# A change to a kernel

A Trainium2 kernel in raw Bass. Each change is traced through the code before it is run; then its result is given, and at the end why.

## The inputs

From the reference program:

~~~python
kernel_name = 'mk_conv_preact_d2_conv_nchw16_2b50f6'
~~~

The reference program's inputs, by name, type and shape:

~~~text
x: float32 [32, 16, 256, 256]
L0_conv_weight: float32 [4, 16, 16, 3, 3]
L0_conv_attn_w1: float32 [4, 16]
L0_conv_attn_b1: float32 [4]
L0_conv_attn_w2: float32 [4, 4]
L0_conv_attn_b2: float32 [4]
L1_conv_ty: float32 [1, 256]
L1_conv_tx: float32 [1, 256]
L1_conv_weights_pole1: complex64 [16, 16, 4]
L1_conv_weights_pole2: complex64 [16, 16, 4]
L1_conv_weights_residue: complex64 [16, 16, 4, 4]
~~~

## The kernel

This version passes the check below. Parts that the changes do not touch are left out, as marked.

~~~python
from contextlib import ExitStack
import numpy as np
import concourse.bass as bass
from concourse import mybir
B, C, H, W = 32, 16, 256, 256
KE = 4
HID = C // 4
NG = 8
M = 4
P = 128
PIX = H * W
EPS = 1e-5
NPAR = KE + 7
PI2 = 6.283185307179586
RI, RO = 8, 6
NJ = -(-H // RO)
NO = RO * C
XP = W + 2
JB = 5
CHUNK = 8
CHUNKS = [(a, min(a + CHUNK, NJ)) for a in range(0, NJ, CHUNK)]
F32 = mybir.dt.float32
# ... lines 23 to 28 stand in the diff
CONST = {}
_at = 0
for _name, _width in (
# ... lines 32 to 38 stand in the diff
NCONST = _at
ORDERED = np.r_[np.arange(0, 128, 2), np.arange(1, 128, 2)]
def wave(k, interleaved):
    half, r = k // 128, k % 128
    if interleaved:
        return ORDERED[64 * half + r // 2], r % 2
    return ORDERED[64 * half + r % 64], r // 64
def basis(interleaved):
    n = np.arange(128)
    fwd = np.zeros((256, 128))
    inv = np.zeros((256, 128))
    for k in range(256):
        a, s = wave(k, interleaved)
        if a == 0:
            fwd[k], weight = np.cos(np.pi * s * n), 1 / 256
        else:
            fwd[k], weight = (np.cos, np.sin)[s](2 * np.pi * ((a * n) % 256) / 256), 2 / 256
        inv[k] = fwd[k] * weight
    return fwd, inv
def constants():
    t = np.zeros((P, NCONST))
    def put(name, value):
        a, b = CONST[name]
        t[:, a:b] = np.asarray(value).reshape(P, b - a)
    p = np.arange(P)
# ... lines 64 to 67 left out
    for name, inv in (("inv_y", iy), ("inv_x", ix)):
        put(name, inv.reshape(2, P, P).transpose(1, 0, 2))
    ci, co = p // 8, p % 16
    put("group_mean", (ci[:, None] // 2 == co[None] // 2) / 16)
    put("chan_mean", (ci[:, None] == co[None]) / 8)
    put("ones", np.ones((P, P)))
    put("sign", np.diag(np.where(p < 64, 1.0, -1.0)))
    put("swap", p[:, None] == (p[None] + 64) % 128)
    put("same16", p[:, None] % 16 == np.arange(16)[None])
    put("group8", ci[:, None] // 2 == np.arange(8)[None])
    put("ident", np.eye(P))
    dy = p // 16
    put("taps", (dy[:, None, None] - np.arange(RO)[None, :, None] == np.arange(3)[None, None]))
    put("centre", (dy[:, None, None] == np.arange(RO)[None, :, None] + 1) & (co[:, None, None] == np.arange(16)[None, None]))
    put("edge", np.stack([dy != 0, dy <= H - RO * (NJ - 1)], 1))
    put("half", np.stack([p < 64, p >= 64], 1))
    put("phase", np.stack([np.where(p < 64, 0.25, 0.5), np.where(p < 64, 0.25, 0.0)], 1))
    for name, inter in (("freq_y", True), ("freq_x", False)):
        v = np.zeros((P, 2, 4))
        for t_ in range(2):
            for q in range(P):
                a, s = wave(t_ * P + q, inter)
                wp = a if a else -128 * s
                wm = -a if a else -128 * s
                v[q, t_] = (wp, wm, (0.5 if a == 0 else 1.0 - s), (0.0 if a == 0 else float(s)))
        put(name, v)
# ... lines 94 to 99 stand in the diff
    def __init__(self, eng, sem, per=None):
        self.eng, self.sem, self.base, self.n, self.per = eng, sem, 0, 0, per
    def sample(self, n):
        if self.per is None:
            raise ValueError("per")
        self.base, self.n = n * self.per, 0
    def link(self, ins):
        self.n += 1
        ins.then_inc(self.sem, 1)
        self.eng.wait_ge(self.sem, self.base + self.n)
    def close(self):
        assert self.n == self.per, (self.n, self.per)
RING = 3
SPAN = 2
assert 5 * SPAN == B // RING
class PoleScratch:
    def __init__(self, nc, ctx):
        new = lambda name, shape: ctx.enter_context(nc.sbuf_tensor(name, shape, F32))
# ... lines 118 to 120 left out
        self.sums = new("pole_sums", [P, 2048])[:]
    def rec(self, k):
        return self.recs[k % 2][:].rearrange("p s n -> p (s n)")
def pole_parts(eng, link, table, pole):
    src = table[:, 1].rearrange("p i n -> p (i n)").rearrange("p (i k m c) -> p i k m c", i=C, k=C, m=M)
    view = lambda t: t[:].rearrange("p (i m k) -> p i k m", i=C, m=M)
# ... lines 127 to 154 left out
def statistics_phase(nc, io, keep, const):
    with ExitStack() as ctx:
        ring = [ctx.enter_context(nc.sbuf_tensor(f"x_in{r}", [P, PIX * C // P], F32)) for r in range(RING)]
        stats = ctx.enter_context(nc.sbuf_tensor("stats0", [P, 16, 6], F32))
# ... lines 159 to 174 left out
        psG = ctx.enter_context(nc.psum_tensor("psG", [P, 512], F32))
        psH = ctx.enter_context(nc.psum_tensor("psH", [P, 512], F32))
        psL = ctx.enter_context(nc.psum_tensor("psL", [P, 512], F32))
        psA = ctx.enter_context(nc.psum_tensor("psA", [P, 512], F32))
        sem = lambda name: ctx.enter_context(nc.semaphore(name))
        const_in, small_in, x_in, x_used = sem("const_in"), sem("small_in"), [sem(f"x_in_{r}") for r in range(RING)], sem("x_used")
        top = ctx.enter_context(nc.sbuf_tensor("top", [P, 6], F32))
        top_own, top_all = sem("top_own"), sem("top_all")
        chain, sums, grouped, rooted, pooled_ok, hid_raw, hid_ok, logits, shifted, expd, att_ok, att_all, params = (
            sem(s) for s in ("chain0", "sums", "grouped", "rooted", "pooled_ok", "hid_raw", "hid_ok", "logits", "shifted", "expd", "att_ok", "att_all", "params_ok"))
        tables = (keep["tab_y"], keep["tab_x"])
        pole = PoleScratch(nc, ctx)
        tyx, w0, om = (ctx.enter_context(nc.sbuf_tensor(a, b, F32)) for a, b in (("tyx", [P, 2, 2]), ("w0", [P, 2]), ("om", [P, 2, 4])))
        t_in, lam_in, om_ok, below, above, pool_chain = (sem(x) for x in ("t_in", "lam_in", "om_ok", "below", "above", "pool_chain"))
        block = ctx.enter_context(nc.Block())
        @block.sync
        def _(sp):
            sp.dma_start(tyx[:, 0], io["ty"][0:1, 0:2].broadcast_to([P, 2])).then_inc(t_in, 16)
            sp.dma_start(tyx[:, 1], io["tx"][0:1, 0:2].broadcast_to([P, 2])).then_inc(t_in, 16)
            sp.dma_start(const[:], io["const"]).then_inc(const_in, 16)
            for axis in range(2):
                flat = io[("p1", "p2")[axis]].rearrange("i k m c -> (i k m c)").rearrange("(o n) -> o n", o=1)
                sp.dma_start(tables[axis][:, 1].rearrange("p i n -> p (i n)"), flat.broadcast_to([P, 2048])).then_inc(lam_in, 16)
            xs = io["x"].rearrange("b c (q h) w -> b (c q) (h w)", q=8)
            def load(b, r):
                sp.dma_start(ring[r][:], xs[bass.ds(b, 1)].rearrange("o p n -> (o p) n")).then_inc(x_in[r], 16)
# ... lines 201 to 206 left out
            src = io["cw"].rearrange("k o i y x -> i (k o) (y x)")
            for dy in range(RI):
                sp.dma_start(keep["cw"][dy * C:(dy + 1) * C], src).then_inc(small_in, 16)
# ... lines 210 to 219 left out
        def _(dve):
# ... lines 221 to 227 left out
            for ax, name in enumerate(("freq_y", "freq_x")):
                fr = cst(const, name).rearrange("p (t f) -> p t f", t=2)[:, :, 0:2]
                dve.tensor_scalar(om[:, ax].rearrange("p (t f) -> p t f", t=2), fr, w0[:, ax:ax + 1], None, ALU.mult).then_inc(om_ok, 1)
            stat_sem = Chain(dve, sums, 16 + 1)
            def sample(b, r):
# ... lines 233 to 236 left out
                ins = dve.bn_stats(stats[:, 15, :], ring[r][:, 15 * 512:16 * 512])
                stat_sem.link(ins)
# ... lines 239 to 241 left out
                dve.tensor_copy(mv[:, :, bass.ds(b, 1)], mv_one[:].rearrange("p (a o) -> p a o", o=1)).then_inc(x_used, 1)
            for k in range(5):
# ... lines 244 to 247 left out
                if k < 4:
                    dve.wait_ge(below, k + 1)
                    dve.reciprocal(pole.rec(k), pole.rec(k)).then_inc(above, 1)
# ... lines 251 to 258 left out
            dve.tensor_tensor(spread[:], mv[:, 0].rearrange("p (b o) -> p b o", o=1).broadcast_to([P, B, NG]),
                              g8.rearrange("p (o g) -> p o g", o=1).broadcast_to([P, B, NG]), ALU.mult).then_inc(grouped, 1)
# ... lines 261 to 264 left out
            dve.tensor_scalar(gstat[:, 1], gstat[:, 1], EPS, None, ALU.add).then_inc(shifted, 1)
# ... lines 266 to 287 left out
            dve.tensor_scalar(hid[0:HID, :], psH[0:HID, 0:B], b1[:, 0:1], 0.0, ALU.add, ALU.max).then_inc(hid_ok, 1)
# ... lines 289 to 291 left out
            dve.tensor_scalar(att[:], att[:], att_1[:, 0:1], None, ALU.subtract).then_inc(shifted, 1)
# ... lines 293 to 297 left out
            dve.tensor_tensor(att_d[:], att[:].rearrange("p (o k) -> p o k", o=1).broadcast_to([B, B, KE]),
                              ident.rearrange("p (b o) -> p b o", o=1).broadcast_to([B, B, KE]), ALU.mult).then_inc(att_ok, 1)
# ... lines 300 to 314 left out
            dve.tensor_reduce(top[:, 3:4], top[:, 0:3], AX.X, ALU.max).then_inc(top_own, 1)
# ... lines 316 to 340 left out
        def _(pool):
# ... lines 342 to 360 left out
            nc.gpsimd.partition_all_reduce(top[:, 4:5], top[:, 3:4], P, bass.bass_isa.ReduceOp.max).then_inc(top_all, 1)
# ... lines 362 to 403 left out
def wave_phase(nc, io, keep, const):
    with ExitStack() as ctx:
        sb = lambda name, shape: ctx.enter_context(nc.sbuf_tensor(name, shape, F32))
        Xs = [ctx.enter_context(nc.sbuf_tensor(f"X{r}", [P, NJ, XP], F16)) for r in range(2)]
        raw_x = sb("raw_x", [P, 2, CHUNK, W])
        U = [sb(f"U{r}", [P, 8192]) for r in range(2)]
# ... lines 410 to 417 left out
        part = sb("part", [P, 4, 2 * P])
# ... lines 419 to 426 left out
        psV = ctx.enter_context(nc.psum_tensor("psV", [P, 2, 2, 512], F32))
        psC = ctx.enter_context(nc.psum_tensor("psC", [P, 2, 512], F32))
        psM = ctx.enter_context(nc.psum_tensor("psM", [P, 512], F32))
        psS = ctx.enter_context(nc.psum_tensor("psS", [P, 512], F32))
        sem = lambda name: ctx.enter_context(nc.semaphore(name))
        table_in = sem("table_in")
        cleared = sem("x_cleared")
        x_in = [sem(f"xc_in{c}") for c in range(len(CHUNKS))]
        high_ok, x_clear, wm_ok = sem("high_ok"), sem("x_clear"), sem("wm_ok")
        values, z_sum, half_ok = sem("values"), sem("z_sum"), sem("half_ok")
        normed, weights = sem("normed"), sem("weights")
        v_filled, v_emptied, c_filled, c_emptied = sem("v_filled"), sem("v_emptied"), sem("c_filled"), sem("c_emptied")
        chain, own, mean_ok = sem("chain1"), sem("own1"), sem("mean_ok")
        part_stats, stat_sum, var_ok, rooted, scale_ok, z_fixed = (sem(s) for s in ("part_stats", "stat_sum", "var_ok", "rooted1", "scale_ok", "z_fixed"))
        m_filled, m_used, g_ok, r_done, rr_ok, rr_stored, c_stored = (sem(s) for s in ("m_filled", "m_used", "g_ok", "r_done", "rr_ok", "rr_stored", "c_stored"))
# ... lines 442 to 450 left out
        def _(sp):
# ... lines 452 to 458 left out
            def load(n, first, end):
                for c, (j0, j1) in list(enumerate(CHUNKS))[first:end]:
                    sp.wait_ge(normed, len(CHUNKS) * n + c + 1)
                    for dy in range(RI):
# ... lines 463 to 465 left out
                        src = sample_of(io["x"], n)[:, :, row:row + RO * (b - a - 1) + 1:RO, :].rearrange("o c j w -> (o c) j w")
# ... lines 467 to 485 left out
        def _(dve):
# ... lines 487 to 495 left out
            def take_values(n):
                dve.tensor_copy(cur[:].rearrange("p (o v) -> p o v", o=1), keep["params"][:, bass.ds(n, 1), :]).then_inc(values, 1)
            def prepare(n):
                lk = c2.link
                dve.wait_ge(values, n + 1)
                flat = lambda k: keep["wt"][:, k].rearrange("p x y o -> p (x y o)")
# ... lines 502 to 508 left out
                dve.tensor_tensor(ws[1][:], wb[:], ws[0][:], ALU.subtract).then_inc(weights, 1)
            def body(n, s, last):
# ... lines 511 to 513 left out
                Y, Z = Yv(s), Zv(s)
                def wave_x(g):
# ... lines 516 to 520 left out
                    for h, op in enumerate((ALU.add, ALU.subtract)):
                        out = Z[:, h, 2 * g:2 * g + 2].rearrange("p i k -> p (i k)")
                        ins = dve.tensor_tensor(out, psV[:, slot, 0], halves[:, slot], op)
                        if h == 0:
                            ins.then_inc(z_sum, 1)
                        else:
                            ins.then_inc(v_emptied, 1)
                def take_mean(g):
                    dve.wait_ge(z_sum, NG * n + g + 1)
                    z0 = Z[:, 0, 2 * g:2 * g + 2, 0]
                    dve.tensor_scalar(z0, z0, sm[:, 4, g:g + 1], None, ALU.add).then_inc(z_fixed, 1)
                for q, (j0, j1) in enumerate(GROUPS):
# ... lines 533 to 537 left out
                    for h, op in enumerate((ALU.add, ALU.subtract)):
                        ins = dve.tensor_tensor(Y[:, h, :, RO * j0:RO * j0 + rows].rearrange("p o y -> p y o"),
                                                psV[:, slot, 0, 0:rows * C].rearrange("p (y o) -> p y o", o=C),
                                                halves[:, slot, 0:rows * C].rearrange("p (y o) -> p y o", o=C), op)
                    ins.then_inc(v_emptied, 1)
                    dve.wait_ge(v_emptied, PAIRS * n + 2 + q + 1)
                    for h in range(2):
                        for g in range(NG):
                            ins = dve.bn_stats(st[:, g, h, q], Y[:, h, 2 * g:2 * g + 2, RO * j0:RO * j0 + rows])
# ... lines 547 to 551 left out
                sv = st[:].rearrange("p g h q (e v) -> p (g h) (q e) v", e=2)
# ... lines 553 to 560 left out
                dve.tensor_tensor(mvx[:, 1], s2[:, :, 0], s2[:, :, 1], ALU.add).then_inc(part_stats, 1)
# ... lines 562 to 569 left out
                dve.tensor_scalar(sm[:, 3], sm[:, 3], EPS, None, ALU.add).then_inc(var_ok, 1)
# ... lines 571 to 593 left out
                for q in range(4):
                    dve.wait_ge(m_filled, 4 * n + q + 1)
                    mm = psM[:].rearrange("p (i c n) -> p i c n", i=4, c=2)
                    for comp in range(2):
                        wv = Wm[:, comp, 4 * q:4 * q + 4].rearrange("p i (o n) -> p i o n", o=1).broadcast_to([P, 4, 2, 64])
                        ins = dve.tensor_tensor(prod[:, comp].rearrange("p i (c n) -> p i c n", c=2), mm, wv, ALU.mult)
                        if comp:
                            ins.then_inc(m_used, 1)
# ... lines 602 to 608 left out
                dve.scalar_tensor_tensor(out=Gx[:, 0:64], in0=Fr1, scalar=-1.0, in1=Fi0, op0=ALU.mult, op1=ALU.subtract).then_inc(g_ok, 1)
# ... lines 610 to 620 left out
        def _(pool):
            def rest(n, c):
                j0, j1 = CHUNKS[c]
                pool.wait_ge(high_ok, len(CHUNKS) * n + c + 1)
                pool.tensor_tensor(Xs[1][:, j0:j1, 1:W + 1], raw_x[:, c % 2, 0:j1 - j0], Xs[0][:, j0:j1, 1:W + 1], ALU.subtract).then_inc(normed, 1)
# ... lines 626 to 629 left out
            pool.wait_ge(table_in, 16 * 2 * M * M)
            for comp in range(2):
                pool.tensor_tensor(Wm[:, comp].rearrange("p i (m k) -> p (i m) k", m=M),
                                   wraw[:, :, comp:comp + 1].broadcast_to([P, C * M, 16]),
                                   cst(const, "same16").rearrange("p (o k) -> p o k", o=1).broadcast_to([P, C * M, 16]), ALU.mult).then_inc(wm_ok, 1)
# ... lines 635 to 640 left out
        def _(pe):
# ... lines 642 to 646 left out
            def body(n, s, last):
                Y, Z, Cc = Yv(s), Zv(s), Cv(s)
                pe.wait_ge(weights, n + 1)
                for q, (j0, j1) in enumerate(GROUPS):
                    pe.wait_ge(v_emptied, PAIRS * n + q + 1)
                    for h in range(2):
                        out = psV[:, (s + q) % 2, h]
                        for j in range(j0, j1):
                            if h == 0 and any(j == a for a, _b in CHUNKS):
                                pe.wait_ge(normed, 2 + len(CHUNKS) * n + chunk_of(j) + 1)
                            for t, (xr, wr) in enumerate((x, w) for x, w in ((0, 0), (0, 1), (1, 0))):
                                for dx in range(3):
                                    mm = pe.matmul(out[:, (j - j0) * NO:(j - j0 + 1) * NO], Xs[xr][:, j, h * P + dx:h * P + dx + P],
                                                   ws[wr][:, dx], start=(t + dx == 0), stop=(t + dx == 4))
                    mm.then_inc(v_filled, 1)
                    if q == NGR // 2 - 1:
                        pole_result(n)
                for kind, g, h in ORDER:
                    if kind == "wave_x":
# ... lines 666 to 669 left out
                        for yh in range(2):
                            for i in range(2):
                                for half in range(2):
                                    a = 256 * i + P * half
                                    mm = pe.matmul(psV[:, (s + q) % 2, yh, a:a + P], Y[:, half, 2 * g + i, yh * P:(yh + 1) * P],
                                                   dft_x[:, half], start=True, stop=True)
                        mm.then_inc(v_filled, 1)
# ... lines 677 to 688 left out
                    elif kind == "pole_y":
# ... lines 690 to 692 left out
                        for i in range(2):
                            for tx in range(2):
                                for t in range(2):
                                    mm = pe.matmul(psC[:, f % 2, 256 * i + P * tx:256 * i + P * (tx + 1)],
                                                   Cc[:, t, 2 * g + i, tx * P:(tx + 1) * P], tab_y[:, t, 2 * g + i], start=(t == 0), stop=(t == 1))
                        mm.then_inc(c_filled, 1)
                    else:
# ... lines 700 to 702 left out
                        for i in range(2):
                            for tx in range(2):
                                mm = pe.matmul(psM[:, 256 * (g % 2) + P * i:256 * (g % 2) + P * (i + 1)],
                                               tab_x[:, tx, 2 * g + i], Eb[:, g % 2, i, tx], start=(tx == 0), stop=(tx == 1))
                        if g % 2:
                            mm.then_inc(m_filled, 1)
# ... lines 709 to 712 left out
        def _(act):
            act.activation(mean128[:], cst(const, "ones"), ACT.Identity, scale=0.25 / PIX).then_inc(mean_ok, 1)
            act.sem_inc(c_emptied, 2)
            act.sem_inc(c_stored, 32)
            def norm(n, c, part):
# ... lines 718 to 727 left out
                for a, b, edge in spans:
                    v = raw_x[:, c % 2, a - j0:b - j0]
                    k = KE + 1 + edge
                    ins = act.activation(v if part else Xs[0][:, a:b, 1:W + 1], v, ACT.Identity,
                                         bias=cur[:, k + 3:k + 4], scale=cur[:, k:k + 1])
                if part:
                    ins.then_inc(high_ok, 1)
# ... lines 735 to 738 left out
            def half(n, s, q, width):
                act.wait_ge(v_filled, PAIRS * n + q + 1)
                act.activation(halves[:, (s + q) % 2, 0:width], psV[:, (s + q) % 2, 1, 0:width], ACT.Identity).then_inc(half_ok, 1)
            def body(n, s, last):
# ... lines 743 to 747 left out
                for kind, g, h in ORDER:
# ... lines 749 to 762 left out
                    if kind == "wave_y":
                        act.activation(dst, psC[:, f % 2], ACT.Identity, scale=r2[:, g:g + 1]).then_inc(c_emptied, 1)
# ... lines 765 to 775 left out
KG = 8
NGRP = 256 // KG
UB = 32
NU = P // UB
HEADS = 8
PAD = 32
def pole_sums(dve, link, const, axis, w0, rw, lam, s, even, odd, swapped):
    n = C * 129
    t = [x[:, 0:n] for x in s]
    v = lambda x: x.rearrange("p (k b) -> p k b", k=C)
    ramp = cst(const, "ramp").rearrange("p (s b) -> p s b", s=2)
    link(dve.tensor_scalar(rw[:], ramp, w0[:, axis:axis + 1], None, ALU.mult))
    re = lam[:, :, 0:1].broadcast_to([P, C, 129])
    im = lam[:, :, 1:2].broadcast_to([P, C, 129])
    for sign in range(2):
        num, rec = t[2 * sign], t[2 * sign + 1]
        w = rw[:, sign:sign + 1, :].broadcast_to([P, C, 129])
        link(dve.tensor_tensor(v(num), im, w, ALU.subtract))
        link(dve.tensor_tensor(rec, num, num, ALU.mult))
        link(dve.tensor_tensor(v(t[4]), re, re, ALU.mult))
        link(dve.tensor_tensor(rec, rec, t[4], ALU.add))
        link(dve.reciprocal(rec, rec))
        link(dve.tensor_tensor(num, num, rec, ALU.mult))
    m0, m1 = cst(const, "half")[:, 0:1], cst(const, "half")[:, 1:2]
    for out, op in ((even, ALU.add), (odd, ALU.subtract)):
        link(dve.tensor_tensor(t[4], t[1], t[3], op))
        link(dve.tensor_tensor(v(t[4]), v(t[4]), re, ALU.mult))
        link(dve.tensor_tensor(t[5], t[0], t[2], op))
        if swapped and out is odd:
            link(dve.tensor_scalar(t[4], t[4], m1, None, ALU.mult))
            link(dve.scalar_tensor_tensor(out=out, in0=t[5], scalar=m0, in1=t[4], op0=ALU.mult, op1=ALU.subtract))
        elif swapped:
            link(dve.tensor_scalar(t[5], t[5], m1, None, ALU.mult))
            link(dve.tensor_tensor(t[5], t[5], v_mask(dve, link, t[4], m0), ALU.add))
            link(dve.tensor_scalar(out, t[5], -1.0, None, ALU.mult))
        else:
            link(dve.tensor_scalar(t[4], t[4], m0, None, ALU.mult))
            link(dve.scalar_tensor_tensor(out=out, in0=t[5], scalar=m1, in1=t[4], op0=ALU.mult, op1=ALU.subtract))
def v_mask(dve, link, t, m):
    link(dve.tensor_scalar(t, t, m, None, ALU.mult))
    return t
def mixing_phase(nc, io, keep):
    with ExitStack() as ctx:
        sb = lambda name, shape: ctx.enter_context(nc.sbuf_tensor(name, shape, F32))
        Dp = [sb(f"D{r}", [P, B * 256 + 192]) for r in range(2)]
# ... lines 821 to 830 stand in the diff
                return D[s].rearrange("p n (h c b) -> p h b c n", h=2, c=2)[:, u // 2, UB * (u % 2) + b0:UB * (u % 2) + b0 + n]
# ... lines 832 to 844 stand in the diff
        const_in, tin, chain, rows_ok, t_filled, t_ok, s_clear = (sem(x) for x in ("const_in2", "tin2", "chain2", "rows_ok", "t_filled", "t_ok", "s_clear"))
# ... lines 846 to 851 stand in the diff
        scratch = [Dp[r][:, 2100 * k:2100 * k + 2100] for r in range(2) for k in range(3)]
        n129 = C * 129
        Be, Bo = flat(S[0], 0, n129), flat(S[0], n129, n129)
# ... lines 855 to 860 stand in the diff
            sp.dma_start(tyx[:, 0], io["ty"][0:1, 0:2].broadcast_to([P, 2])).then_inc(tin, 16)
            sp.dma_start(tyx[:, 1], io["tx"][0:1, 0:2].broadcast_to([P, 2])).then_inc(tin, 16)
            wqv = wq.rearrange("p (k m c) -> p k m c", k=C, m=M)
            for c in range(2):
                for p in range(M):
                    a = c * 64 + p * 16
                    for r, name in enumerate(("p1", "p2")):
                        sp.dma_start(lam[r][a:a + 16], io[name][:, :, p, :]).then_inc(tin, 16)
                    for m in range(M):
                        sp.dma_start(wqv[a:a + 16, :, m], io["res"][:, :, m, p]).then_inc(tin, 16)
            sp.wait_ge(stdp_ok, 1)
            src = io["coef"].rearrange("b (g r) i l -> g (r i) b l", r=KG)
            def load(g, s):
                sp.dma_start(D[s], src[bass.ds(g, 1)].rearrange("o p b l -> (o p) b l")).then_inc(d_in[s], 16)
            load(0, 0)
            load(1, 1)
            def body(g, s, more):
                sp.wait_ge(m_emptied, 4 + 4 * NU * (g + 1))
                sp.dma_start(src[bass.ds(g, 1)].rearrange("o p b l -> (o p) b l"), D[s]).then_inc(d_stored, 16)
# ... lines 880 to 882 left out
            with sp.Fori(0, NGRP - 3, 2) as it:
                for s in range(2):
                    body(it + s, s, True)
            for s in range(2):
                body(NGRP - 2 + s, s, False)
        def empty_straight(eng, copy, U, s, f, quads, done):
            sign, h = f // 2, f % 2
            eng.wait_ge(s_filled, 4 * U + f + 1)
            Sv = S[s][:].rearrange("p b q n -> p (b q) n")
            for a in quads:
                col = 32 * a + 16 * sign + 8 * h
                ins = copy(Sv[32 * a:32 * a + 32, :, col:col + 8], psG[32 * a:32 * a + 32, f].rearrange("p (k n) -> p n k", k=8))
            ins.then_inc(done, 1)
        @block.vector
        def _(dve):
            link = Chain(dve, chain).link
            dve.wait_ge(const_in, 16)
            dve.wait_ge(tin, 16 * (2 + 2 * M * (2 + M)))
            link(dve.tensor_tensor(w0[:], tyx[:, :, 1], tyx[:, :, 0], ALU.subtract))
# ... lines 902 to 908 stand in the diff
            link(dve.scalar_tensor_tensor(out=xs[0], in0=wr, scalar=m0, in1=xs[2], op0=ALU.mult, op1=ALU.subtract))
            link(dve.tensor_scalar(xs[2], wr, m1, None, ALU.mult))
# ... lines 911 to 947 stand in the diff
                empty_straight(dve, dve.tensor_copy, U, s, 3, (0, 1, 2, 3), s_dve)
            band(0)
            dve.sem_inc(s_dve, 2)
# ... lines 951 to 965 stand in the diff
        @block.scalar
        def _(act):
            act.wait_ge(const_in, 16)
            act.activation(minus[:], c_("half")[:, 0:1], ACT.Identity, bias=c_("minus_one"), scale=0.0).then_inc(minus_ok, 1)
            for k in range(C):
                act.wait_ge(t_filled, k + 1)
                b = psG[:, k % 4]
                act.activation(T[:, k, :, 0], b[:, 0:P], ACT.Identity, scale=0.25)
                act.activation(T[:, k, :, 1], b[:, 256:256 + P], ACT.Identity, scale=0.25).then_inc(minus_ok, 1)
                act.wait_ge(minus_ok, k + 2)
                act.activation(T[:, k, 0:1, 1], b[:, P:P + 1], ACT.Identity, scale=0.25).then_inc(t_ok, 1)
            act.sem_inc(s_act, 3)
            def empty(U, s):
                copy = lambda out, in_: act.activation(out, in_, ACT.Identity)
                empty_straight(act, copy, U, s, 0, (0, 1, 2, 3), s_act)
                empty_straight(act, copy, U, s, 1, (0, 1, 2, 3), s_act)
                empty_straight(act, copy, U, s, 2, (0, 1), s_act)
            act.wait_ge(s_clear, 1)
            empty(0, 0)
            def body(g, s, last):
                for u in range(NU):
                    if not (last and u == NU - 1):
                        empty(g * NU + u + 1, (u + 1) % 2)
            for_samples(act, body)
# ... lines 990 to 995 stand in the diff
                U = g * NU + u
                v = columns(s, u, 0, UB)
                if u == 0:
                    pool.wait_ge(d_in[s], 8 * (g - s) + 16)
                pool.wait_ge(mixed, 4 * U + 4)
                pool.tensor_tensor(R[u % 2][:, :, 0], v[:, :, 1], minus[:, 0:1].rearrange("p (o n) -> p o n", o=1).broadcast_to([P, UB, B]), ALU.mult)
                pool.tensor_copy(R[u % 2][:, :, 1], v[:, :, 0]).then_inc(turned, 1)
            turn(0, 0, 0)
            def body(g, s, last):
                for u in range(NU):
                    U = g * NU + u
                    pool.wait_ge(m_emptied, 4 * U + 4)
                    pool.tensor_tensor(raw[:], columns(s, u, 0, UB), stdp[:].rearrange("p (a o n) -> p a o n", a=1, o=1).broadcast_to([P, UB, 2, B]),
                                       ALU.mult).then_inc(raw_ok, 1)
                    if u < NU - 1:
                        turn(g, u + 1, s)
                    elif not last:
                        turn(g + 1, 0, 1 - s)
            for_samples(pool, body)
        @block.tensor
        def _(pe):
            pe.wait_ge(rows_ok, 1)
            for k in range(C):
                if k >= 4:
                    pe.wait_ge(t_ok, k - 3)
                pe.matmul(psG[:, k % 4, 0:129], lhs[0][:, P * k:P * (k + 1)], Be[:, 129 * k:129 * (k + 1)], start=True, stop=True)
                pe.matmul(psG[:, k % 4, 256:256 + P], lhs[1][:, P * k:P * (k + 1)], Bo[:, 129 * k:129 * k + P], start=True, stop=True).then_inc(t_filled, 1)
            pe.wait_ge(t_ok, C)
            def coefficients(g, u):
                U = g * NU + u
                if u == 0:
                    pe.wait_ge(bd_ok, g + 1)
                for f in range(4):
                    if f < 3:
                        pe.wait_ge(s_act, 3 * U + f + 1)
                    if f > 1:
# ... lines 1032 to 1040 stand in the diff
                for u in range(NU):
                    U = g * NU + u
                    turns = R[u % 2][:].rearrange("p b c n -> p (b c n)")
                    if u < NU - 1:
                        coefficients(g, u + 1)
                    elif not last:
                        coefficients(g + 1, 0)
                    pe.wait_ge(s_act, 3 * U + 6)
                    pe.wait_ge(s_dve, 2 * U + 4)
                    pe.wait_ge(turned, U + 1)
                    for f in range(4):
                        pe.wait_ge(m_emptied, 4 * U + f + 1)
                        for h in range(HEADS):
                            b = HEADS * f + h
                            if u == 0 and b == 0:
                                own = columns(s, 0, 0, 1)[:, 0]
                                pe.matmul(psX[:, f, 0:B], S[0][:, 0, 0], own[:, 0], start=True, stop=True)
                                mm = pe.matmul(psX[:, f, B:2 * B], S[0][:, 0, 1], own[:, 1], start=True, stop=True)
                                continue
                            full = h < HEADS - 1
                            wide = 64 + (PAD if full else 0)
                            out = psX[:, f, 64 * h:64 * h + wide]
                            straight = columns(s, u, b, 1, 3) if full else columns(s, u, b, 1)[:, 0]
                            pe.matmul(out, S[u % 2][:, b, 0], straight, start=True, stop=False)
                            mm = pe.matmul(out, S[u % 2][:, b, 1], turns[:, 64 * b:64 * b + wide], start=False, stop=True)
                        mm.then_inc(mixed, 1)
            for_samples(pe, body)
def inverse_phase(nc, io, keep):
    with ExitStack() as ctx:
        sb = lambda name, shape: ctx.enter_context(nc.sbuf_tensor(name, shape, F32))
        G = [sb(f"G{r}", [P, 2, C, 256]) for r in range(2)]
# ... lines 1072 to 1078 left out
        lam = [sb(f"lamE{r}", [P, C, 2]) for r in range(2)]
# ... lines 1080 to 1082 left out
        psA = ctx.enter_context(nc.psum_tensor("psA3", [P, 4, 512], F32))
        psB = ctx.enter_context(nc.psum_tensor("psB3", [P, 2, 512], F32))
        sem = lambda name: ctx.enter_context(nc.semaphore(name))
        tin, chain, own, arg_ok, fun_ok, e_ok = (sem(x) for x in ("tin3", "chain3", "own3", "arg_ok", "fun_ok", "e_ok"))
        g_in = [ctx.enter_context(nc.semaphore(f"g_in{r}")) for r in range(2)]
        stored = [ctx.enter_context(nc.semaphore(f"stored{q}")) for q in range(4)]
        ha_ok, hb_ok, t_filled, t_emptied, a_filled, a_emptied, b_filled, b_emptied = (sem(x) for x in ("ha_ok", "hb_ok", "t3_filled", "t3_emptied", "a_filled", "a_emptied", "b_filled", "b_emptied"))
        block = ctx.enter_context(nc.Block())
        TF = C * W // 512
        flat = lambda t: t[:].rearrange("p a b c -> p (a b c)")
        scr = [flat(G[0])[:, 0:4096], flat(G[0])[:, 4096:8192], flat(G[1])[:, 0:4096], flat(G[1])[:, 4096:8192]]
        @block.sync
        def _(sp):
# ... lines 1096 to 1099 left out
            sp.dma_start(tt[:, 0], io["ty"].broadcast_to([P, 256])).then_inc(tin, 16)
            sp.dma_start(tt[:, 1], io["tx"].broadcast_to([P, 256])).then_inc(tin, 16)
            for c in range(2):
                for p in range(M):
                    r0 = c * 64 + p * 16
                    for r, name in enumerate(("p1", "p2")):
                        sp.dma_start(lam[r][r0:r0 + 16], io[name][:, :, p, :]).then_inc(tin, 16)
            sp.wait_ge(e_ok, 2)
            def load(n, s):
                src = sample_of(io["coef"], n).rearrange("o (t p) i k -> (o t) p (i k)", t=2)
                for t in range(2):
                    sp.dma_start(G[s][:, t].rearrange("p i k -> p (i k)"), src[t]).then_inc(g_in[s], 16)
# ... lines 1112 to 1135 left out
        def _(dve):
# ... lines 1137 to 1141 left out
            dve.wait_ge(tin, 16 * (4 + 4 * M))
            for ax in range(2):
# ... lines 1144 to 1152 left out
                dve.tensor_tensor(v(mag), lam[ax][:, :, 0:1].broadcast_to([P, C, 256]), time, ALU.mult).then_inc(arg_ok, 1)
            for ax in range(2):
# ... lines 1155 to 1161 left out
                dve.tensor_tensor(E2[:, :, P:2 * P], v[:, :, 0], v[:, :, 1], ALU.subtract).then_inc(e_ok, 1)
            def body(n, s, last):
                dve.wait_ge(b_emptied, C * n + 2)
                ins = dve.tensor_copy(bt[:].rearrange("p (o g) -> p o g", o=1), keep["bias"][:, bass.ds(n, 1), :])
                ins.then_inc(own, 1)
                dve.wait_ge(own, n + 1)
                for k in range(C + LAG_B):
                    if k < C:
# ... lines 1170 to 1172 left out
                        dve.tensor_tensor(Zr[:, k % 4, :, P:2 * P], even, odd, ALU.subtract).then_inc(a_emptied, 1)
# ... lines 1174 to 1183 left out
                    dve.scalar_tensor_tensor(out=out[:, :, P:2 * P], in0=even, scalar=mean, in1=odd, op0=ALU.add,
                                             op1=ALU.subtract).then_inc(b_emptied, 1)
# ... lines 1186 to 1209 left out
        def _(pe):
            pe.wait_ge(e_ok, 2)
            def body(n, s, last):
# ... lines 1213 to 1217 left out
                for k in range(C + LAG_B):
                    if k < C:
                        pe.wait_ge(a_emptied, C * n + k + 1)
                        for tx in range(2):
                            for t in range(2):
                                a = 256 * tx + P * t
                                mm = pe.matmul(psA[:, k % 4, a:a + P], G[s][:, t, k, P * tx:P * tx + P], inv[:, 0, t], start=True, stop=True)
                        mm.then_inc(a_filled, 1)
# ... lines 1226 to 1231 left out
                    for h in range(2):
                        out = psB[:, i % 2, 256 * h:256 * h + 256]
                        pe.matmul(out, E1[:, i, P * h:P * h + P], Tm[:, i], start=True, stop=False)
                        for t in range(2):
                            mm = pe.matmul(out[:, P * t:P * t + P], Zr[:, i % 4, t, P * h:P * h + P], inv[:, 1, t], start=False, stop=(t == 1))
                    mm.then_inc(b_filled, 1)
# ... lines 1238 to 1244 left out
        a, b, const = a - SMALL[0], b - SMALL[0], const["small"]
# ... lines 1246 to 1248 left out
def build(nc, *args):
    io = dict(zip(("x", "cw", "w1", "b1", "w2", "b2", "ty", "tx", "p1", "p2", "res", "const", "coef", "rbd", "out"), args))
    with ExitStack() as ctx:
        keep = {name: ctx.enter_context(nc.sbuf_tensor(name, [P, B, NG], F32))
                for name in ("bias",
                             "std2")}
        with ExitStack() as front:
            sb = lambda name, shape: front.enter_context(nc.sbuf_tensor(name, shape, F32))
            const = sb("const", [P, NCONST])
# ... lines 1258 to 1260 left out
            keep["scale"] = sb("scale", [P, 2])
            with ExitStack() as first:
                keep["cw"] = first.enter_context(nc.sbuf_tensor("cw", [P, KE * C, 9], F32))
# ... lines 1264 to 1282 left out
        args.append(nc.dram_tensor(k, a.shape, F32, kind="ExternalInput").ap())
# ... lines 1284 to 1289 left out
~~~

## The check

Each version is built for the chip and then run in the instruction-level simulator with its race detector on. The run must end, and the outputs must be finite and agree with the reference within bounds. A version can fail by a data race, a semaphore race, a deadlock, NaN or inf, wrong values, a read of memory that it has not written, or a refusal by the build. The simulator fills memory that was never written with NaN and refuses most reads of bytes that still belong to an earlier tile.

## Change 1, to the kernel above

~~~diff
--- before.py
+++ after.py
@@ -23,6 +23,7 @@
 F16 = mybir.dt.float16
 PIX_SCALE = 64.0
 W_TOP = 1024.0
+TABLE_TOP = 16384.0
 ALU = mybir.AluOpType
 ACT = mybir.ActivationFunctionType
 AX = mybir.AxisListType
@@ -32,7 +33,7 @@
     ("dft_x", 256), ("dft_y", 256), ("inv_y", 256), ("inv_x", 256),
     ("group_mean", 128), ("chan_mean", 128), ("ones", 128), ("sign", 128), ("swap", 128),
     ("group8", 8), ("ident", 128), ("taps", 18), ("centre", 96), ("edge", 2), ("phase", 2), ("freq_y", 8), ("freq_x", 8),
-    ("half", 2), ("same16", 16), ("ramp", 258), ("minus_one", 1), ("keep8", 8),
+    ("half", 2), ("same16", 16), ("ramp", 258), ("minus_one", 1), ("quarter", 4), ("keep8", 8),
 ):
     CONST[_name] = (_at, _at + _width)
     _at += _width
@@ -94,6 +95,7 @@
     ramp = np.r_[ORDERED, -128, -ORDERED, -128]
     put("ramp", np.broadcast_to(ramp, (P, 258)))
     put("minus_one", -np.ones(P))
+    put("quarter", p[:, None] // 32 == np.arange(4)[None])
     put("keep8", (co[:, None] // 2 == np.arange(8)[None]))
     return t.astype(np.float32)
 class Chain:
@@ -821,10 +823,9 @@
         S = [sb(f"S{r}", [P, UB, 2, P]) for r in range(2)]
         R = [sb(f"R{r}", [P, UB, 2, B]) for r in range(2)]
         raw = sb("raw", [P, UB, 2, B])
-        A = sb("A", [P, C, 129])
-        A2 = sb("A2", [P, C, 129])
-        Tp = sb("T", [P, C * P * 2 + PAD])
-        T = Tp[:, 0:C * P * 2].rearrange("p (k b q) -> p k b q", k=C, q=2)
+        sb16 = lambda name, shape: ctx.enter_context(nc.sbuf_tensor(name, shape, F16))
+        A16 = [sb16(f"A16_{r}", [P, 2, C, 129]) for r in range(2)]
+        T16 = sb16("T16", [P, 2, C * P * 2])
         D = [t[:, 0:B * 256].rearrange("p (n l) -> p n l", n=B) for t in Dp]
         def columns(s, u, b0, n, streams=2):
             if streams == 2:
@@ -832,13 +833,15 @@
             start = 128 * (u // 2) + UB * (u % 2) + b0
             v = Dp[s][:, start:start + B * 256].rearrange("p (n l) -> p n l", n=B)[:, :, 0:192]
             return v.rearrange("p n (c o) -> p c n o", c=3)[:, :, :, 0]
-        bd = sb("bd", [P, 2, C, P])
+        bd = sb16("bd", [P, 2, 2, C, P])
         const = sb("const2", [P, SMALL[1] - SMALL[0]])
         lam = [sb(f"lam{r}", [P, C, 2]) for r in range(2)]
         same_neg = sb("same_neg", [P, 16])
+        same = sb16("same", [P, 2, 16])
+        back_x, back_y, back_g = sb("back_x", [P, P]), sb("back_y", [P, NGRP]), sb("back_g", [P, 2])
         minus = sb("minus", [P, 1])
         stdp = sb("stdp", [P, B])
-        tyx, w0, rw = sb("tyx2", [P, 2, 2]), sb("w02", [P, 2]), sb("rw", [P, 2, 129])
+        tyx, w0 = sb("tyx2", [P, 2, 2]), sb("w02", [P, 2])
         psG = ctx.enter_context(nc.psum_tensor("psG2", [P, 4, 512], F32))
         psX = ctx.enter_context(nc.psum_tensor("psX", [P, 4, 512], F32))
         sem = lambda name: ctx.enter_context(nc.semaphore(name))
@@ -846,6 +849,8 @@
         d_in = [ctx.enter_context(nc.semaphore(f"d_in{r}")) for r in range(2)]
         d_stored, bd_ok, s_filled, s_act, s_dve = (sem(x) for x in ("d_stored", "bd_ok", "s_filled", "s_act", "s_dve"))
         turned, raw_ok, mixed, m_emptied, minus_ok, stdp_ok = (sem(x) for x in ("turned", "raw_ok", "mixed", "m_emptied", "minus_ok", "stdp_ok"))
+        own_x, all_x, own_y, all_y, back_ok = (sem(x) for x in ("own_x", "all_x", "own_y", "all_y", "back_ok"))
+        scaled = sem("scaled")
         block = ctx.enter_context(nc.Block())
         c_ = lambda name: cst_small(const, name)
         flat = lambda t, a, n: t[:].rearrange("p a b c -> p (a b c)")[:, a:a + n]
@@ -855,6 +860,12 @@
         wq = flat(S[0], 2 * n129, C * M * 2)
         xs = [flat(S[0], 2 * n129 + 128 + 64 * r, 64) for r in range(3)]
         lhs = [flat(S[1], 2048 * r, 2048) for r in range(2)]
+        T32 = flat(S[1], 4096, C * P * 2)
+        T = T32.rearrange("p (k b q) -> p k b q", k=C, q=2)
+        rw = flat(R[0], 0, 2 * 129).rearrange("p (s b) -> p s b", s=2)
+        most_x = flat(R[1], 0, 2 * P).rearrange("p (r b) -> p r b", r=2)
+        most_y = flat(R[1], 2 * P, 3 * 129).rearrange("p (r b) -> p r b", r=3)
+        A32 = [Dp[r][:, 6300:6300 + n129] for r in range(2)]
         @block.sync
         def _(sp):
             sp.dma_start(const[:], io["const"][:, SMALL[0]:SMALL[1]]).then_inc(const_in, 16)
@@ -902,7 +913,6 @@
             link(dve.reciprocal(w0[:], w0[:]))
             link(dve.tensor_scalar(w0[:], w0[:], PI2 / 256, None, ALU.mult))
             pole_sums(dve, link, {"small": const}, 1, w0, rw, lam[1], scratch, Be, Bo, False)
-            link(dve.memset(Tp[:, C * P * 2:], 0.0))
             m0, m1 = c_("half")[:, 0:1], c_("half")[:, 1:2]
             wr, wi = (wq.rearrange("p (n c) -> p n c", c=2)[:, :, r] for r in range(2))
             link(dve.tensor_scalar(xs[2], wi, m1, None, ALU.mult))
@@ -911,37 +921,72 @@
             link(dve.scalar_tensor_tensor(out=xs[1], in0=wi, scalar=m0, in1=xs[2], op0=ALU.mult, op1=ALU.add))
             link(dve.tensor_scalar(xs[2], xs[1], -1.0, None, ALU.mult))
             link(dve.tensor_scalar(same_neg[:], c_("same16"), -1.0, None, ALU.mult))
-            same = c_("same16").rearrange("p (a o i) -> p a o i", a=1, o=1)
+            link(dve.tensor_copy(same[:, 0], c_("same16")))
+            link(dve.tensor_copy(same[:, 1], same_neg[:]))
+            on_channel = c_("same16").rearrange("p (a o i) -> p a o i", a=1, o=1)
             for r, parts in enumerate(((xs[0], xs[1]), (xs[2], xs[0]))):
                 for c, x in enumerate(parts):
                     out = lhs[r].rearrange("p (k c m i) -> p c k m i", k=C, c=2, m=M)[:, c]
                     ins = dve.tensor_tensor(out, x.rearrange("p (k m o) -> p k m o", k=C, o=1).broadcast_to([P, C, M, 16]),
-                                            same.broadcast_to([P, C, M, 16]), ALU.mult)
+                                            on_channel.broadcast_to([P, C, M, 16]), ALU.mult)
             ins.then_inc(rows_ok, 1)
-            pole_sums(dve, link, {"small": const}, 0, w0, rw, lam[0], scratch, A[:].rearrange("p k b -> p (k b)"),
-                      A2[:].rearrange("p k b -> p (k b)"), True)
+            pole_sums(dve, link, {"small": const}, 0, w0, rw, lam[0], scratch, A32[0], A32[1], True)
+            def largest(parts, out, tmp):
+                for r, x in enumerate(parts):
+                    for sign, op in enumerate((ALU.max, ALU.min)):
+                        link(dve.tensor_reduce(tmp if r + sign else out, x.rearrange("p k b -> p b k"), AX.X, op))
+                        if sign:
+                            link(dve.tensor_scalar(tmp, tmp, -1.0, None, ALU.mult))
+                        if r + sign:
+                            link(dve.tensor_tensor(out, out, tmp, ALU.max))
+                return dve.tensor_scalar(out, out, 1e-30, None, ALU.max)
+            def split(x, scale, high, low):
+                link(dve.tensor_tensor(x, x, scale, ALU.mult))
+                link(dve.tensor_copy(high, x))
+                link(dve.tensor_tensor(low, x, high, ALU.subtract))
+            largest([x.rearrange("p (k b) -> p k b", k=C) for x in A32], most_y[:, 0], most_y[:, 1]).then_inc(own_y, 1)
+            dve.wait_ge(t_ok, C)
+            largest([T[:, :, :, q] for q in range(2)], most_x[:, 0], most_x[:, 1]).then_inc(own_x, 1)
+            dve.wait_ge(all_y, 1)
+            link(dve.tensor_tensor(most_y[:, 1, 0:1], most_y[:, 1, 0:1], most_y[:, 1, 128:129], ALU.max))
+            link(dve.tensor_copy(most_y[:, 1, 128:129], most_y[:, 1, 0:1]))
+            link(dve.reciprocal(most_y[:, 2], most_y[:, 1]))
+            link(dve.tensor_scalar(most_y[:, 2], most_y[:, 2], TABLE_TOP, None, ALU.mult))
+            for r in range(2):
+                v = lambda x: x.rearrange("p (k b) -> p k b", k=C)
+                split(v(A32[r]), most_y[:, 2:3].broadcast_to([P, C, 129]), A16[r][:, 0], A16[r][:, 1])
+            pick = most_y[:, 0, 0:P].rearrange("p (g a) -> p g a", a=4)
+            link(dve.tensor_tensor(pick, most_y[:, 1, 0:P].rearrange("p (g a) -> p g a", a=4),
+                                   c_("quarter").rearrange("p (o a) -> p o a", o=1).broadcast_to([P, NGRP, 4]), ALU.mult))
+            link(dve.tensor_reduce(back_y[:], pick, AX.X, ALU.add))
+            link(dve.tensor_scalar(back_y[:], back_y[:], 1.0 / TABLE_TOP, None, ALU.mult))
+            dve.wait_ge(all_x, 1)
+            link(dve.tensor_scalar(back_x[:], most_x[:, 1], 1.0 / TABLE_TOP, None, ALU.mult))
+            link(dve.reciprocal(most_x[:, 0], back_x[:]))
+            v = lambda x: x.rearrange("p (k b q) -> p k b q", k=C, q=2)
+            split(v(T32), most_x[:, 0].rearrange("p (a b o) -> p a b o", a=1, o=1).broadcast_to([P, C, P, 2]), v(T16[:, 0]), v(T16[:, 1]))
             for r in range(2):
                 link(dve.memset(Dp[r][:, B * 256:], 0.0))
             kv = raw[:].rearrange("p a b c -> p (a b c)")[:, 0:B * NG].rearrange("p (b g) -> p b g", g=NG)
             link(dve.tensor_tensor(kv, keep["std2"][:], c_("keep8").rearrange("p (o g) -> p o g", o=1).broadcast_to([P, B, NG]), ALU.mult))
             dve.tensor_reduce(stdp[:], kv, AX.X, ALU.add).then_inc(stdp_ok, 1)
-            dve.wait_ge(t_ok, C)
             dve.memset(S[0][:], 0.0)
             dve.memset(S[1][:], 0.0).then_inc(s_clear, 1)
             def band(g):
                 first = isinstance(g, int) and g == 0
-                v = bd[:].rearrange("p s k (a c i) -> p s c k a i", a=4, c=2)
-                for sign, (cos_in, sin_in, mask) in enumerate(((A, A2, None), (A2, A, None))):
-                    for cs, src in ((0, cos_in), (1, sin_in)):
-                        negative = sign == 1 and cs == 0
-                        mk = (same_neg[:] if negative else c_("same16")).rearrange("p (a o i) -> p a o i", a=1, o=1)
-                        sv = src[:, :, bass.ds(g * 4, 4)].rearrange("p k (a o) -> p k a o", o=1)
-                        out = v[:, sign, cs]
-                        ins = dve.tensor_tensor(out, sv.broadcast_to([P, C, 4, 16]), mk.broadcast_to([P, C, 4, 16]), ALU.mult)
-                        if first and sign == 1 and cs == 1:
-                            link(ins)
-                            ins = dve.tensor_tensor(out[:, :, 0], src[:, :, 128:129].broadcast_to([P, C, 16]),
-                                                    c_("same16").rearrange("p (o i) -> p o i", o=1).broadcast_to([P, C, 16]), ALU.mult)
+                for part in range(2):
+                    v = bd[:, part].rearrange("p s k (a c i) -> p s c k a i", a=4, c=2)
+                    for sign, tabs in enumerate(((0, 1), (1, 0))):
+                        for cs, r in enumerate(tabs):
+                            mk = same[:, 1 if sign == 1 and cs == 0 else 0].rearrange("p (a o i) -> p a o i", a=1, o=1)
+                            src = A16[r][:, part]
+                            sv = src[:, :, bass.ds(g * 4, 4)].rearrange("p k (a o) -> p k a o", o=1)
+                            out = v[:, sign, cs]
+                            ins = dve.tensor_tensor(out, sv.broadcast_to([P, C, 4, 16]), mk.broadcast_to([P, C, 4, 16]), ALU.mult)
+                            if first and sign == 1 and cs == 1:
+                                link(ins)
+                                ins = dve.tensor_tensor(out[:, :, 0], src[:, :, 128:129].broadcast_to([P, C, 16]),
+                                                        same[:, 0:1].broadcast_to([P, C, 16]), ALU.mult)
                 ins.then_inc(bd_ok, 1)
             def empty(U, s):
                 empty_straight(dve, dve.tensor_copy, U, s, 2, (2, 3), s_dve)
@@ -951,15 +996,24 @@
             dve.sem_inc(m_emptied, 4)
             empty(0, 0)
             def body(g, s, last):
+                dve.tensor_copy(back_g[:, s:s + 1], back_y[:, bass.ds(g, 1)]).then_inc(back_ok, 1)
                 for u in range(NU):
                     U = g * NU + u
                     if not (last and u == NU - 1):
                         empty(U + 1, (u + 1) % 2)
+                    if u == 0:
+                        dve.wait_ge(back_ok, g + 1)
                     if u == NU - 2 and not last:
                         band(g + 1)
                     dve.wait_ge(raw_ok, U + 1)
                     for f in range(4):
                         dve.wait_ge(mixed, 8 + 4 * U + f + 1)
+                        at = UB * u + HEADS * f
+                        pf = psX[:, f].rearrange("p (b n) -> p b n", b=HEADS)
+                        dve.scalar_tensor_tensor(out=pf, in0=pf, scalar=back_g[:, s:s + 1], op0=ALU.mult, op1=ALU.mult,
+                                                 in1=back_x[:, at:at + HEADS].rearrange("p (b o) -> p b o", o=1).broadcast_to([P, HEADS, 2 * B])).then_inc(scaled, 1)
+                    for f in range(4):
+                        dve.wait_ge(scaled, 4 * U + f + 1)
                         dve.tensor_tensor(columns(s, u, HEADS * f, HEADS), psX[:, f].rearrange("p (b c n) -> p b c n", b=HEADS, c=2),
                                           raw[:, HEADS * f:HEADS * f + HEADS], ALU.add).then_inc(m_emptied, 1)
             for_samples(dve, body)
@@ -990,6 +1044,10 @@
         @block.gpsimd
         def _(pool):
             pool.sem_inc(mixed, 8)
+            pool.wait_ge(own_y, 1)
+            nc.gpsimd.partition_all_reduce(most_y[:, 1], most_y[:, 0], P, bass.bass_isa.ReduceOp.max).then_inc(all_y, 1)
+            pool.wait_ge(own_x, 1)
+            nc.gpsimd.partition_all_reduce(most_x[:, 1], most_x[:, 0], P, bass.bass_isa.ReduceOp.max).then_inc(all_x, 1)
             pool.wait_ge(minus_ok, 1)
             pool.wait_ge(stdp_ok, 1)
             def turn(g, u, s):
@@ -1032,9 +1090,9 @@
                         pe.wait_ge(s_dve, 2 * U + f - 1)
                     for k in range(8):
                         kk = 8 * (f % 2) + k
-                        wide = 64 + (PAD if k < 7 else 0)
                         at = (kk * P + UB * u) * 2
-                        mm = pe.matmul(psG[:, f, 64 * k:64 * k + wide], bd[:, f // 2, kk], Tp[:, at:at + wide], start=True, stop=True)
+                        for t, (b, x) in enumerate(((0, 0), (0, 1), (1, 0))):
+                            mm = pe.matmul(psG[:, f, 64 * k:64 * k + 64], bd[:, b, f // 2, kk], T16[:, x, at:at + 64], start=(t == 0), stop=(t == 2))
                     mm.then_inc(s_filled, 1)
             coefficients(0, 0)
             def body(g, s, last):
~~~

### Trace

1. Hunks in order.
   - `TABLE_TOP` and the constant `quarter` (4 columns, between `minus_one` and `keep8`).
   - `A`, `A2`, `Tp` go. `A16` (two [P,2,C,129]), `T16` and `bd` become fp16 high/low pairs.
   - New tiles `same`, `back_x`, `back_y`, `back_g`; `rw` is no longer its own tile.
   - Semaphores `own_x`, `all_x`, `own_y`, `all_y`, `back_ok`, `scaled`.
   - Overlays: `T32` in S[1], `rw` in R[0], `most_x`/`most_y` in R[1], `A32` in Dp.
   - DVE setup: maxima, split, back scales; the `t_ok` wait moves up; `band` covers two parts.
   - Mixing: an in-place scale of psX, then the old add.
   - Pool: two `partition_all_reduce`. PE: three fp16 matmuls per slice, 64 wide.

2. Constant. `put("quarter", ...)` yields 128x4 for a width of 4. The definition of `SMALL` is left out; the new entry lies between `half` and `keep8`, both already read through `c_`, so any contiguous range holding those holds it.

3. Space. `bd` was 2·16·128·4 = 16384 bytes and is 2·2·16·128·2 = 16384. `T16` takes 16384 against 16512. `A16` takes 2·8256 = 16512, as `A` and `A2` did. Additions are 64+512+128+8+16 = 728; `rw` gives back 1032. Mixing shrinks. The earlier phases grow by 16 bytes, and their total cannot be formed here.

4. Overlay bounds. S[1] holds 8192 floats: `lhs` 0..4096, `T32` 4096..8192. R holds 2048: `rw` 258; `most_x` 0..256, `most_y` 256..643. Dp holds 8384: scratch ends at 6300 and `A32` runs 6300..8364. None overlap inside a buffer.

5. Do overlays meet a later owner too early? ACT writes T while PE reads `lhs` in the other half of S[1]. The memsets of S[0] and S[1] follow `dve.wait_ge(t_ok, C)` and the linked split of T32. `A32` overlaps both the pad memset at 8192 and the D loads. The memset comes after linked reads; the loads wait `stdp_ok`, later still. Apart from its all-reduces into `most_x` and `most_y`, Pool writes R only in `turn`, behind `pool.wait_ge(stdp_ok, 1)`, while the last use of `most_x` is linked before that. Every owner changes behind a wait.

6. `largest`. For r=0, sign=0, `out` is the max; then tmp is the min, negated, and merged. For r=1 tmp is refilled twice. All are linked, and the returned clamp carries `own_y` or `own_x`. Could pool's write of `most_y[:, 1]` hit DVE's use of it as tmp? Its last reader is linked before the clamp, and pool waits `own_y`. DVE rewrites `most_y[:, 0]` as `pick` only after `all_y`; `most_x[:, 0]` is rewritten after `all_x`. Pool touches SBUF only, so its inability to reach PSUM is respected.

7. Is there a wait cycle in setup? Pool needs `own_x`, DVE needs `t_ok` = 16 first, ACT needs `t_filled`, PE needs `rows_ok`, which DVE gives before the second `pole_sums`. `pool.sem_inc(mixed, 8)` precedes the waits. `minus_ok` comes from ACT alone. The chain runs one way.

8. Range of the split. The scale is 16384/max per wave, so fp16 sees at most 16384 in magnitude, under 65504. The clamp 1e-30 gives at most about 1.6e34 from the reciprocals, finite in fp32. High plus low keeps about 22 bits, and only low·low is dropped. Products in psG reach about 2.7e8 each, harmless in fp32.

9. Is the scale undone on the right axes? `bd` columns are (a c i), so a = p//32. `empty_straight` puts quad a into columns 32a.., so psX partition p carries wave 4g + p//32. `pick` selects exactly that by `quarter`, and `back_y[:, g]` sums it. Group 0 overwrites one slice with table entry 128; the code sets entries 0 and 128 of `most_y[:, 1]` to their common max before the reciprocal, so both share a scale. On x, T[...,0,1] holds the -128 wave, and `most_x` merges both q. `back_x[:, at:at+8]` with `at = 32u+8f` matches b = 8f+h of block u: 0 first, 72 for u=2 f=1, 120..127 last.

10. `band` mapping. Sign 0 used (A, A2), now (0,1); sign 1 used (A2, A), now (1,0), negative for cs=0. Each part repeats the entry-128 overwrite after `link(ins)`. `bd_ok` rises once per band, on the last instruction. Is `bd` rewritten under PE? At u=2 DVE's `empty(U+1)` has waited s_filled to 4(U+1)+4, the last coefficients of group g. That covers every matmul of g on both parts.

11. PE coefficients. Per slice k: start on t=0, stop on t=2, the three consecutive. The Trainium skill's PSUM page says a start clears bits over the whole bank but not data; finished slices keep their values, and no two groups are open at once. Operands: `T16[:, x, at:at+64]` begins at 256·kk+64·u, ending at 15·256+192+64 = 4096. The T pad is not needed, as no read passes 4096. First read of T16 is behind `bd_ok`, which follows the linked split.

12. psX scaling. U=0, f=0: wait mixed ≥ 9, scale bank 0, `scaled` = 1; f=3: 13, `scaled` = 4. The second loop waits 1..4 then adds. U=5 waits 21..24; U=127 waits 509..512. DVE alone increments `scaled`. Does delaying m_emptied until all four banks are mixed stall PE? PE at U, bank 3, needs m_emptied ≥ 4U+4, met by the initial 4 and all blocks before U. No cycle. PE reaches bank f of U+1 only after the add on it, so no bank collision arises. One PSUM tensor input, fp32 output: legal.

13. `back_g`. Body g writes column s, `back_ok` = g+1, and DVE waits it at u=0 before any scale. The column's earlier readers, group g-2, were waited on through `scaled`. The write is thus safe both ways.

14. The third stream of `columns(..., 3)` reads, for u=2 or 3, cells DVE wrote in block U-2; PE's m_emptied wait covers U-1 complete to bank f, hence all of U-2. The deferral does not open this.

15. Weighing: the riskiest new accesses are the A32/T32 overlays, closed by links ahead of `stdp_ok` and `s_clear`, and the shared entry 0/128 scale, closed by the max and copy. What remains uncertain is the wider all-reduce and the numeric bound. The forecast is a pass.

Verdict before the run: it passes the check (chance of passing: 82 in 100).

### Result

The version passed the check.

## Why change 1 passed

A near version was refused by the build:

~~~text
AssertionError: ran out of SBUF while allocating tensor back_x (dt.float32[128, 128]); need 512B, have 180B (base=229164, top=229344)
  line 1343, in kernel: build(nc, *args)
  line 1322, in build: mixing_phase(nc, io, keep)
  line 842, in mixing_phase: back_x, back_y, back_g = sb("back_x", [P, P]), sb("back_y", [P, NGRP]), sb("back_g", [P, 2])
  line 821, in <lambda>: sb = lambda name, shape: ctx.enter_context(nc.sbuf_tensor(name, shape, F32))
~~~

From that version to this one (the hunks that bear on the fault; 2 others are left out):

~~~diff
--- before.py
+++ after.py
@@ -839,9 +839,8 @@
         same_neg = sb("same_neg", [P, 16])
         same = sb16("same", [P, 2, 16])
-        most_x, most_y = sb("most_x", [P, 2, P]), sb("most_y", [P, 3, 129])
         back_x, back_y, back_g = sb("back_x", [P, P]), sb("back_y", [P, NGRP]), sb("back_g", [P, 2])
         minus = sb("minus", [P, 1])
         stdp = sb("stdp", [P, B])
-        tyx, w0, rw = sb("tyx2", [P, 2, 2]), sb("w02", [P, 2]), sb("rw", [P, 2, 129])
+        tyx, w0 = sb("tyx2", [P, 2, 2]), sb("w02", [P, 2])
         psG = ctx.enter_context(nc.psum_tensor("psG2", [P, 4, 512], F32))
         psX = ctx.enter_context(nc.psum_tensor("psX", [P, 4, 512], F32))
@@ -864,4 +863,7 @@
         T32 = flat(S[1], 4096, C * P * 2)
         T = T32.rearrange("p (k b q) -> p k b q", k=C, q=2)
+        rw = flat(R[0], 0, 2 * 129).rearrange("p (s b) -> p s b", s=2)
+        most_x = flat(R[1], 0, 2 * P).rearrange("p (r b) -> p r b", r=2)
+        most_y = flat(R[1], 2 * P, 3 * 129).rearrange("p (r b) -> p r b", r=3)
         A32 = [Dp[r][:, 6300:6300 + n129] for r in range(2)]
         @block.sync
~~~

The tight place is SBUF in `mixing_phase`. The change adds `same`, `back_x`, `back_y`, `back_g` and workspaces for the maxima. The lines that keep it within bounds are `most_x = flat(R[1], 0, 2 * P)` and `most_y = flat(R[1], 2 * P, 3 * 129)`; `rw = flat(R[0], 0, 2 * 129)` frees further room. All three are setup values placed in buffers that the loop uses later.

The near version gave `most_x` and `most_y` tiles of their own, 1024 + 1548 = 2572 bytes per partition, and kept `rw`, 1032 bytes. The message reports `need 512B, have 180B` at `back_x`. Without the 2572 bytes, 2752 remain there. `back_x`, `back_y`, `back_g`, `minus`, `stdp`, `tyx` and `w0` need 804 by their sizes, so roughly 1,900 are left. Keeping `rw` as a tile would also fit by this sum, with over 800 left (not run). The limit and the base come from the message, the sizes from the code.

The borrowing is sound because Pool's first `turn` stands behind `pool.wait_ge(stdp_ok, 1)`, and `stdp_ok` follows the linked last reads of `most_x`, `most_y` and `rw`.

The near version's `view` form of `largest` was not run.

On a chip. No chip run of this version is shown, and a pass in the simulator leaves that open.

The trace in hindsight. The forecast was right. Steps 3, 4 and 5 decide it: 728 bytes added, 1032 returned by `rw` and 128 by `T16` make mixing roughly 400 bytes smaller; the overlays stay inside their buffers and change owner behind waits. The near version would have grown by about 3,200.

Step 12 is false in one number: "f=3: 13". The wait is `8 + 4 * U + f + 1`, which is 12 for U=0, f=3. Its conclusion stands.

Step 3 left the earlier phases' total open, and step 2 rested on the left-out `SMALL`; the passing build and run settle both. The numeric bound and the wider all-reduce, left uncertain in step 15, are settled for the simulator check only.

To carry over. When a change to a nearly full SBUF phase adds setup workspaces, add up the bytes of every new tile; where they are views of loop buffers instead, check the bounds and that the loop's first write waits for the last setup read.
